# Four conditional residual layers with LoRA adapters and top-two expert gating

A Trainium2 kernel in raw Bass, and a series of changes to it. Each change is traced through the code, then its result is given.

The kernel first folds the shared weights into SBUF: the tensor engine multiplies the identity-augmented weight matrices into `M`, and the low-rank factors into `S` and into scratch rows in HBM. Each of these products runs on a high and a low float32r part, the high part written by ScalarE and the low part by VectorE. It then walks 16 blocks of 128 rows, two batch items each: `layer0` applies the per-item adapter, `nar` in `bank[4]` collects the narrow products, and the wide products collect in `bank[2 * s]` and `bank[2 * s + 1]`. ScalarE and VectorE each copy one half of the result to `ost[s]`, from which the sync engine stores it, while GpSimd prepares `BD` and the adapter columns of `S`. Every engine has its own program, and counting semaphores such as `s_y`, `s_yfree`, `s_st` and `s_dc` order them.

## The inputs

The reference program's inputs, by name, type and shape:

~~~text
x: float32 [32, 64, 1024]
itok_B_0_15: int32 [32]
itok_B_0_2: int32 [32]
itok_B_0_7: int32 [32]
L0_cond_weights: float32 [16, 64, 64]
L1_cond_W: float32 [1024, 1024]
L1_cond_lora_A: float32 [16, 1024, 16]
L1_cond_lora_B: float32 [16, 16, 1024]
L2_cond_W: float32 [1024, 1024]
L2_cond_lora_A: float32 [5, 1024, 32]
L2_cond_lora_B_w: float32 [1024, 32]
L3_cond_W: float32 [1024, 1024]
L3_cond_Wr: float32 [8, 1024]
L3_cond_A: float32 [8, 16, 1024]
L3_cond_B: float32 [8, 1024, 16]
~~~

## The kernel

This version passes the check below.

~~~python
from contextlib import ExitStack
import concourse.bass as bass
from concourse import mybir
F32 = mybir.dt.float32
F32R = mybir.dt.float32r
I32 = mybir.dt.int32
U32 = mybir.dt.uint32
ALU = mybir.AluOpType
ACT = mybir.ActivationFunctionType
P = 128
BANK = 512
LANG_BIAS = 5.0
SCALE2 = 16 / 32
SCALE3 = 32.0 / 16.0
def cond_resid_kernel(nc, x, idx_adapter, idx_labeler, idx_language, w0, w1, a1, b1, w2, a2, b2, w3, wr, a3, b3, out):
    B, T, D = x.shape
    NA, _, R1 = a1.shape
    NL, _, R2 = a2.shape
    E, R3, _ = a3.shape
    K = D // P
    PER = P // T
    NB = B // PER
    assert PER == 2 and K == 8 and D == 2 * BANK and E * R3 == P and NB % 2 == 0
    ER = E * R3
    C3 = ER + E
    A2C = NL * R2
    EC = C3 + A2C
    SC = EC + PER * R1
    XC = D + EC
    SEG1 = 3 * R1
    SEG2 = 3 * R2
    NROW = K + NA * R1 // P
    WIDTH = [BANK, BANK, EC]
    ACC_A = 3 * (K + 1)
    ACC_B = 3 * NROW
    def f32(ap):
        return ap.bitcast(F32)
    def above(engine, semaphore, value):
        if not isinstance(value, int) or value > 0:
            engine.wait_ge(semaphore, value)
    def held(engine, value):
        if isinstance(value, int):
            return value
        register = engine.alloc_register()
        engine.reg_mov(register, value)
        return engine.snap(register)
    BASE = 16512
    X0, Y0, Z0 = BASE, BASE + 65536, BASE + 150016
    R0 = Z0 + 37376
    V0 = R0 + 3 * 4096
    Q0 = V0 + 8192
    def at(name, shape, dtype, offset):
        return nc.alloc_sbuf_tensor_at(name, shape, dtype, offset=offset)
    def pair(name, shape, offset):
        size = 4
        for n in shape[1:]:
            size *= n
        return at(name + "_hi", shape, F32R, offset), at(name + "_lo", shape, F32R, offset + size)
    W2S = pair("w2s", [P, K, D], X0)
    M = pair("m", [P, K, D], X0)
    EX = [pair("e0", [P, K, BANK], Y0), pair("e1", [P, K, BANK], Y0 + 32768),
          pair("e2", [P, K, EC], Y0 + 65536)]
    G = [pair("g0", [P, K, BANK], Y0 + 32768), pair("g1", [P, K, BANK], Z0),
         pair("g2", [P, K, C3], Y0)]
    W1T = [pair("w1t0", [P, K, P], Z0), pair("w1t1", [P, K, P], Z0 + 8192)]
    S = pair("s", [P, K, SC], Z0 + 16384)
    raw = [at(f"raw{n}", [P, D], F32, R0 + 4096 * n) for n in range(3)]
    b1stage = pair("b1stage", [P, BANK], R0 + 8192)
    a1raw = at("a1raw", [P, NA, K * R1], F32, V0)
    B2X = pair("b2x", [P, K, 3 * R2], V0)
    q = [Q0]
    def small(name, shape, dtype=F32):
        size = 4
        for n in shape[1:]:
            size *= n
        t = at(name, shape, dtype, q[0])
        q[0] += -(-size // 32) * 32
        return t
    ident = small("ident", [P, P])
    b2stage = small("b2stage", [SEG2, BANK], F32R)
    idx_a = small("idx_a", [1, B], I32)
    idx_l = small("idx_l", [1, B], I32)
    lang = small("lang", [P, B], I32)
    langf = small("langf", [P, NB])
    iota = small("iota", [P, E])
    bias = small("bias", [P, NB, E])
    h2f = small("h2f", [P, R2])
    lg = small("lg", [P, E])
    top = small("top", [P, 8])
    topi = small("topi", [P, 8], U32)
    topf = small("topf", [P, 2])
    ex = small("ex", [P, 1])
    den = small("den", [P, 1])
    gw = small("gw", [P, 2])
    gm = small("gm", [P, 2, E])
    gate = small("gate", [P, E])
    assert q[0] <= 229344
    q[0] = Y0
    XS = (small("xs_hi", [P, K, P], F32R), small("xs_lo", [P, K, P], F32R))
    XT = [(small(f"xt{s}_hi", [P, K, P], F32R), small(f"xt{s}_lo", [P, K, P], F32R)) for s in range(2)]
    b1s = [small(f"b1s{s}", [2 * SEG1, XC], F32R) for s in range(2)]
    b2s = small("b2s", [SEG2, D + C3], F32R)
    ost = [small(f"ost{s}", [P, D]) for s in range(2)]
    bdraw = [small(f"bdraw{s}", [P, P]) for s in range(2)]
    bdsum = small("bdsum", [P, P])
    BD = (small("bd_hi", [P, P], F32R), small("bd_lo", [P, P], F32R))
    h1c = small("h1c", [P, 2 * SEG1], F32R)
    h1T = small("h1T", [2 * SEG1, P], F32R)
    h2c = small("h2c", [P, 3, R2], F32R)
    h2T = small("h2T", [SEG2, P], F32R)
    gh = small("gh", [P, E, R3])
    GHT = (small("ght_hi", [P, P], F32R), small("ght_lo", [P, P], F32R))
    b3raw = small("b3raw", [P, E, K * R3])
    b3p = small("b3p", [P, K, ER])
    B3 = (small("b3_hi", [P, D], F32R), small("b3_lo", [P, D], F32R))
    assert q[0] <= Z0
    with ExitStack() as ctx:
        bank = [ctx.enter_context(nc.psum_tensor(f"bank{n}", [P, BANK], F32)) for n in range(8)]
        def sem(name):
            return ctx.enter_context(nc.semaphore(name))
        b1scr = nc.dram_tensor("b1scr", (NA, 3, R1, XC), F32).ap()
        b2scr = nc.dram_tensor("b2scr", (SEG2, D + C3), F32).ap()
        s_idx = sem("s_idx")
        s_raw = [sem(f"s_raw{n}") for n in range(3)]
        s_free = [sem(f"s_free{n}") for n in range(3)]
        s_a2 = [sem(f"s_a2{n}") for n in range(2)]
        s_a1 = sem("s_a1")
        s_id = sem("s_id")
        s_cst = sem("s_cst")
        s_diag = sem("s_diag")
        s_sh = sem("s_sh")
        s_sl = sem("s_sl")
        s_tp = sem("s_tp")
        s_th = sem("s_th")
        s_tl = sem("s_tl")
        s_acc = sem("s_acc")
        s_acch = sem("s_acch")
        s_accl = sem("s_accl")
        s_b2st = sem("s_b2st")
        s_b1st = sem("s_b1st")
        s_bdz = sem("s_bdz")
        s_w0 = [sem(f"s_w0{n}") for n in range(2)]
        s_b1s = [sem(f"s_b1s{n}") for n in range(2)]
        s_b2s = sem("s_b2s")
        s_b3 = sem("s_b3")
        s_b3p = sem("s_b3p")
        s_b3t = sem("s_b3t")
        s_b3h = sem("s_b3h")
        s_b3l = sem("s_b3l")
        s_bd = sem("s_bd")
        s_bdc = sem("s_bdc")
        s_a1g = sem("s_a1g")
        s_a1c = sem("s_a1c")
        s_z = sem("s_z")
        s_xh = sem("s_xh")
        s_l0 = sem("s_l0")
        s_xth = sem("s_xth")
        s_xtl = sem("s_xtl")
        s_small = sem("s_small")
        s_h1c = sem("s_h1c")
        s_h2c = sem("s_h2c")
        s_ht = sem("s_ht")
        s_hts = sem("s_hts")
        s_ghl = sem("s_ghl")
        s_dc = sem("s_dc")
        s_top = sem("s_top")
        s_ex = sem("s_ex")
        s_gh = sem("s_gh")
        s_y = sem("s_y")
        s_yfree = [sem("s_yfree0"), sem("s_yfree1")]
        s_st = [sem(f"s_st{n}") for n in range(2)]
        w1rows = w1.rearrange("(p k) o -> k p o", k=K)
        b1rows = b1.rearrange("(n a) r o -> n (a r) o", n=NROW - K)
        items = [("a3", 0), ("wr", 0), ("b2", 0)] + [("w2", k) for k in range(K)] + [("w3", k) for k in range(K)] \
            + [("a2", 0), ("a2", 1)]
        A2SPLIT = [range(0, 3), range(3, NL)]
        TG_W3 = 3
        TG_W1 = TG_W3 + 2 * K
        place = {it: n % 3 for n, it in enumerate(items)}
        landed, read_out = {}, {}
        arrived, freed = [0, 0, 0], [0, 0, 0]
        for it in items:
            s = place[it]
            if it[0] != "a2":
                arrived[s] += 1
                landed[it] = (s_raw[s], 16 * arrived[s])
            if it[0] in ("a3", "wr", "w3"):
                read_out[it] = (s_tp, {"a3": 2, "wr": 3, "w3": TG_W3 + 2 * it[1] + 2}[it[0]])
            else:
                freed[s] += 1
                read_out[it] = (s_free[s], freed[s])
        W1IN = arrived
        XIN = [arrived[s] + NROW // 2 for s in range(2)]
        XOUT = freed[:2]
        ACC_ORDER = [2, 0, 1]
        def acc_bank(n):
            return bank[n % 6] if n < ACC_A else bank[(n - ACC_A) % 6]
        xrows = x.rearrange("(n s) t d -> n (s t) d", s=PER)
        orows = out.rearrange("(n s) t d -> n (s t) d", s=PER)
        block = ctx.enter_context(nc.Block())
        @block.sync
        def _(sp):
            def load(it):
                s, n = place[it], items.index(it)
                if n >= 3:
                    sp.wait_ge(*read_out[items[n - 3]])
                kind, n = it
                if kind == "a2":
                    dst = raw[s][:, 0:3 * K * R2].rearrange("p (l k r) -> p l k r", l=3, k=K)
                    n = it[1]
                    for m, l in enumerate(A2SPLIT[n]):
                        sp.dma_start(dst[:, m], a2[l].rearrange("(k p) r -> p k r", p=P)).then_inc(s_a2[n], 16)
                    return
                dst, src = raw[s][:, :], None
                if kind == "a3":
                    src = a3.rearrange("e r d -> (e r) d")
                elif kind == "wr":
                    dst, src = raw[s][0:E, :], wr
                elif kind == "b2":
                    dst, src = raw[s][:, 0:K * R2].rearrange("p (k r) -> p k r", k=K), b2.rearrange("(k p) r -> p k r", p=P)
                elif kind == "w2":
                    src = w2[n * P:(n + 1) * P, :]
                elif kind == "w3":
                    src = w3[n * P:(n + 1) * P, :]
                sp.dma_start(dst, src).then_inc(s_raw[s], 16)
            for it in items[:3]:
                load(it)
            sp.dma_start(idx_a[:, :], idx_adapter.rearrange("(a n) -> a n", a=1)).then_inc(s_idx, 16)
            sp.dma_start(idx_l[:, :], idx_labeler.rearrange("(a n) -> a n", a=1)).then_inc(s_idx, 16)
            sp.dma_start(lang[:, :], idx_language.partition_broadcast(P)).then_inc(s_idx, 16)
            for it in items[3:]:
                load(it)
            def load_rows(u, before, src):
                sp.wait_ge(*before)
                sp.dma_start(raw[u][:, :], src).then_inc(s_raw[u], 16)
            for u in range(2):
                load_rows(u, read_out[items[len(items) - 3 + u]], w1rows[u])
            sp.wait_ge(s_acc, ACC_A)
            sp.dma_start(a1raw[:, :, :], a1.rearrange("a (p k) r -> p a (k r)", k=K)).then_inc(s_a1, 16)
            with sp.Fori(1, K // 2) as i:
                for u in range(2):
                    load_rows(u, (s_tp, TG_W1 + 2 * (2 * i + u - 1)), w1rows[bass.ds(2 * i + u, 1)].rearrange("a p o -> (a p) o"))
            for u in range(2):
                load_rows(u, (s_tp, TG_W1 + 2 * (K + u - 1)), b1rows[u])
            for u in range(2):
                load_rows(u, (s_tp, TG_W1 + 2 * (NROW + u - 1)), xrows[u])
            sp.wait_ge(s_acc, ACC_A + ACC_B)
            sp.wait_ge(s_idx, 48)
            sp.wait_ge(s_bdz, 2)
            def adapter(n):
                return sp.value_load(idx_a[0:1, bass.ds(n, 1)], min_val=0, max_val=NA - 1)
            def load_w0(b, s):
                for h in range(PER):
                    a = adapter(PER * b + h)
                    sp.dma_start(bdraw[s][h * T:(h + 1) * T, h * T:(h + 1) * T],
                                 w0[bass.ds(a, 1)].rearrange("a c d -> (a c) d")).then_inc(s_w0[s], 16)
            def load_b1s(b, s):
                for h in range(PER):
                    a = adapter(PER * b + h)
                    sp.dma_start(f32(b1s[s][h * SEG1:(h + 1) * SEG1, :]),
                                 b1scr[bass.ds(a, 1)].rearrange("a s r c -> (a s r) c")).then_inc(s_b1s[s], 16)
            load_w0(0, 0)
            sp.wait_ge(s_b1st, 16 * 3 * 3 * (NROW - K))
            load_b1s(0, 0)
            sp.wait_ge(s_b2st, 16 * 3)
            sp.dma_start(f32(b2s[:, :]), b2scr).then_inc(s_b2s, 16)
            sp.dma_start(b3raw[:, :, :], b3.rearrange("e (p k) r -> p e (k r)", k=K)).then_inc(s_b3, 16)
            load_w0(1, 1)
            load_b1s(1, 1)
            def block_io(i, s, last):
                b = 2 * i + s
                if not last:
                    sp.wait_ge(s_free[s], i + XOUT[s] + 1)
                    sp.dma_start(raw[s][:, :], xrows[bass.ds(b + 2, 1)].rearrange("a t d -> (a t) d")).then_inc(s_raw[s], 16)
                    sp.wait_ge(s_bd, b + 1)
                    load_w0(b + 2, s)
                sp.wait_ge(s_yfree[0], b + 1)
                sp.wait_ge(s_yfree[1], b + 1)
                if last:
                    sp.dma_start(orows[b], ost[s][:, :]).then_inc(s_st[s], 16)
                else:
                    sp.dma_start(orows[bass.ds(b, 1)].rearrange("a t d -> (a t) d"), ost[s][:, :]).then_inc(s_st[s], 16)
                if not last:
                    load_b1s(b + 2, s)
            for s in range(2):
                block_io(0, s, False)
            with sp.Fori(1, NB // 2 - 1) as i:
                for s in range(2):
                    block_io(i, s, False)
            for s in range(2):
                block_io(NB // 2 - 1, s, True)
            for s in range(2):
                sp.wait_ge(s_st[s], 16 * (NB // 2))
        @block.gpsimd
        def _(pool):
            nc.gpsimd.memset(ident[:, :], 0.0).then_inc(s_id, 1)
            pool.wait_ge(s_id, 1)
            nc.gpsimd.affine_select(out=ident[:, :], in_=ident[:, :], compare_op=ALU.not_equal, fill=1.0,
                                    base=0, pattern=[[-1, P]], channel_multiplier=1).then_inc(s_id, 1)
            for m, c in enumerate(ACC_ORDER):
                w = C3 if c == 2 else BANK
                pool.wait_ge(s_accl, (K + 1) * (m + 1))
                pool.dma_start(b2scr[:, BANK * c:BANK * c + w], f32(b2stage[:, 0:w])).then_inc(s_b2st, 16)
            for n in range(K, NROW):
                rows = b1scr[(n - K) * P // R1:(n - K + 1) * P // R1]
                for c in range(3):
                    pool.wait_ge(s_accl, ACC_A + 3 * n + c + 1)
                    for seg, half in enumerate((0, 1, 0)):
                        pool.dma_start(rows[:, seg, :, BANK * c:BANK * c + WIDTH[c]],
                                       f32(b1stage[half][:, 0:WIDTH[c]])).then_inc(s_b1st, 16)
            pool.wait_ge(s_acc, ACC_A + ACC_B)
            for s in range(2):
                nc.gpsimd.memset(bdraw[s][:, :], 0.0).then_inc(s_bdz, 1)
            pool.wait_ge(s_idx, 48)
            pool.wait_ge(s_a1, 16)
            def diagonal(i, s):
                b = 2 * i + s
                pool.wait_ge(s_w0[s], 32 * i + 32)
                above(pool, s_l0, 2 * b)
                nc.gpsimd.tensor_tensor(bdsum[:, :], bdraw[s][:, :], ident[:, :], ALU.add).then_inc(s_bdc, 1)
                value = held(pool, 2 * b + 1)
                pool.wait_ge(s_id, 2)
                pool.wait_ge(s_bdc, value)
                nc.gpsimd.tensor_copy(BD[0][:, :], bdsum[:, :]).then_inc(s_bdc, 1)
                pool.wait_ge(s_bdc, 2 * b + 2)
                nc.gpsimd.tensor_tensor(BD[1][:, :], bdsum[:, :], f32(BD[0][:, :]), ALU.subtract).then_inc(s_bd, 1)
            def adapters(b):
                a = [pool.value_load(idx_a[0:1, bass.ds(PER * b + h, 1)], min_val=0, max_val=NA - 1) for h in range(PER)]
                a1_of = [a1raw[:, bass.ds(n, 1), :].rearrange("p a (k r) -> p (a k) r", k=K) for n in a]
                free, there = held(pool, 3 * b), held(pool, 2 * b + 2)
                pool.wait_ge(s_id, 2)
                above(pool, s_small, free)
                for h in range(PER):
                    lo, hi = EC + h * R1, EC + (h + 1) * R1
                    nc.gpsimd.tensor_copy(S[0][:, :, lo:hi], a1_of[h]).then_inc(s_a1c, 1)
                pool.wait_ge(s_id, 2)
                pool.wait_ge(s_a1c, there)
                for h in range(PER):
                    lo, hi = EC + h * R1, EC + (h + 1) * R1
                    nc.gpsimd.tensor_tensor(S[1][:, :, lo:hi], a1_of[h], f32(S[0][:, :, lo:hi]), ALU.subtract).then_inc(s_a1g, 1)
            pool.wait_ge(s_bdz, 2)
            diagonal(0, 0)
            adapters(0)
            diagonal(0, 1)
            adapters(1)
            diagonal(1, 0)
            adapters(2)
            diagonal(1, 1)
            with pool.Fori(1, NB // 2 - 1) as i:
                adapters(2 * i + 1)
                diagonal(i + 1, 0)
                adapters(2 * i + 2)
                diagonal(i + 1, 1)
            adapters(NB - 1)
        @block.scalar
        def _(act):
            def split_hi(dst, src, landed_at):
                act.wait_ge(*landed_at)
                nc.scalar.activation(dst, src, ACT.Copy).then_inc(s_sh, 1)
            def turn_hi(g, dst, src):
                act.wait_ge(s_tp, g + 1)
                nc.scalar.activation(dst, src, ACT.Copy).then_inc(s_th, 1)
            def turned_w3(g):
                rb, h = divmod(g - TG_W3, 2)
                c, r = divmod(rb, BANK // P)
                return G[c], (slice(4 * h, 4 * h + 4), slice(r * P, (r + 1) * P))
            for g in range(2):
                turn_hi(g, G[2][0][:, 4 * g:4 * g + 4, 0:ER], bank[6 + g % 2].rearrange("p (k n) -> p k n", k=4))
            turn_hi(2, G[2][0][:, :, ER:C3], bank[6][:, 0:K * E].rearrange("p (k n) -> p k n", k=K))
            s = place[("b2", 0)]
            split_hi(B2X[0][:, :, :].rearrange("p k (m r) -> p k m r", m=3),
                     raw[s][:, 0:K * R2].rearrange("p (k m r) -> p k m r", k=K, m=1).to_broadcast([P, K, 3, R2]),
                     landed[("b2", 0)])
            for k in range(K):
                split_hi(W2S[0][:, k, :], raw[place[("w2", k)]][:, :], (s_diag, k + 1))
            n = 0
            for m, c in enumerate(ACC_ORDER):
                w = C3 if c == 2 else BANK
                for ob in range(K + 1):
                    if m < 2 and ob > 0:
                        g = TG_W3 + K * m + ob - 1
                        dst, (ks, cs) = turned_w3(g)
                        turn_hi(g, dst[0][:, ks, cs], bank[6 + g % 2].rearrange("p (k n) -> p k n", k=4))
                    if m == 2 and ob in (1, 2):
                        a2_hi = A2SPLIT[ob - 1]
                        act.wait_ge(s_a2[ob - 1], 16 * len(a2_hi))
                        lo = C3 + R2 * a2_hi[0]
                        nc.scalar.activation(EX[2][0][:, :, lo:lo + R2 * len(a2_hi)].rearrange("p k (l r) -> p l k r", r=R2),
                                             raw[place[("a2", ob - 1)]][:, 0:len(a2_hi) * K * R2].rearrange(
                                                 "p (l k r) -> p l k r", k=K, r=R2), ACT.Copy).then_inc(s_sh, 1)
                    if ob == K and m > 0:
                        act.wait_ge(s_b2st, 16 * m)
                    act.wait_ge(s_acc, n + 1)
                    if ob < K:
                        nc.scalar.activation(EX[c][0][:, ob, 0:w], acc_bank(n)[:, 0:w], ACT.Copy).then_inc(s_acch, 1)
                    else:
                        nc.scalar.activation(b2stage[:, 0:w], acc_bank(n)[0:SEG2, 0:w], ACT.Copy).then_inc(s_acch, 1)
                    n += 1
            def turn_rows(i, u):
                for h in range(2):
                    g = TG_W1 + 2 * (2 * i + u) + h
                    if h == 0:
                        act.wait_ge(s_acc, ACC_A + 3 * (2 * i + u - 1) if not isinstance(i, int) or i > 0 else ACC_A)
                    act.wait_ge(s_tp, g + 1)
                    nc.scalar.activation(W1T[u][0][:, 4 * h:4 * h + 4, :],
                                         bank[6 + (TG_W1 + h) % 2].rearrange("p (k n) -> p k n", k=4), ACT.Copy).then_inc(s_th, 1)
            def rows_hi(i, u, lora):
                for c in range(3):
                    n = ACC_A + 3 * (2 * i + u) + c
                    act.wait_ge(s_id, 2)
                    act.wait_ge(s_acc, n + 1)
                    src = acc_bank(ACC_A + 3 * u + c)[:, 0:WIDTH[c]]
                    if lora:
                        done = 9 * (u if i == K // 2 else 0) + 3 * c
                        if done:
                            act.wait_ge(s_b1st, 16 * done)
                        dst = b1stage[0][:, 0:WIDTH[c]]
                    elif c < 2:
                        dst = M[0][:, bass.ds(2 * i + u, 1), BANK * c:BANK * (c + 1)].rearrange("p a n -> p (a n)")
                    else:
                        dst = S[0][:, bass.ds(2 * i + u, 1), 0:EC].rearrange("p a n -> p (a n)")
                    nc.scalar.activation(dst, src, ACT.Copy).then_inc(s_acch, 1)
            turn_rows(0, 0)
            turn_rows(0, 1)
            rows_hi(0, 0, False)
            with act.Fori(1, K // 2) as i:
                turn_rows(i, 0)
                rows_hi(i - 1, 1, False)
                turn_rows(i, 1)
                rows_hi(i, 0, False)
            turn_rows(K // 2, 0)
            rows_hi(K // 2 - 1, 1, False)
            turn_rows(K // 2, 1)
            rows_hi(K // 2, 0, True)
            rows_hi(K // 2, 1, True)
            def x_hi(i, s):
                b = 2 * i + s
                act.wait_ge(s_raw[s], 16 * i + 16 * (XIN[s] + 1))
                above(act, s_l0, 2 * b)
                nc.scalar.activation(XS[0][:, :, :], raw[s].rearrange("t (p k) -> t k p", k=K), ACT.Copy).then_inc(s_xh, 1)
            def xt_hi(b, s):
                for h in range(2):
                    act.wait_ge(s_l0, 2 * b + h + 1)
                    nc.scalar.activation(XT[s][0][:, 4 * h:4 * h + 4, :],
                                         bank[5 + h].rearrange("p (k n) -> p k n", k=4), ACT.Copy).then_inc(s_xth, 1)
            def block_hi(i, s, last):
                b = 2 * i + s
                t = bank[7]
                if not last:
                    x_hi(i + s, 1 - s)
                act.wait_ge(s_ht, 3 * b + 1)
                nc.scalar.activation(h1T[:, :], t[0:2 * SEG1, 0:P], ACT.Copy).then_inc(s_hts, 1)
                if not last:
                    above(act, s_y, 2 * b)
                    xt_hi(b + 1, 1 - s)
                act.wait_ge(s_ht, 3 * b + 2)
                nc.scalar.activation(h2T[:, :], t[0:SEG2, P:2 * P], ACT.Copy).then_inc(s_hts, 1)
                act.wait_ge(s_top, b + 1)
                nc.scalar.activation(ex[:, :], top[:, 0:1], ACT.Exp, bias=top[:, 1:2], scale=-1.0).then_inc(s_ex, 1)
                act.wait_ge(s_ht, 3 * b + 3)
                nc.scalar.activation(GHT[0][:, :], t[:, 2 * P:3 * P], ACT.Copy).then_inc(s_hts, 1)
                act.wait_ge(s_y, 2 * b + 1)
                above(act, s_st[s], 16 * i)
                nc.scalar.activation(ost[s][:, 0:BANK], bank[2 * s][:, :], ACT.Copy).then_inc(s_yfree[0], 1)
            act.wait_ge(s_acc, ACC_A + ACC_B)
            x_hi(0, 0)
            xt_hi(0, 0)
            for h in range(2):
                act.wait_ge(s_b3t, h + 1)
                nc.scalar.activation(B3[0].rearrange("q (p k) -> q k p", k=K)[:, 4 * h:4 * h + 4, :],
                                           bank[2 + h].rearrange("p (k n) -> p k n", k=4), ACT.Copy).then_inc(s_b3h, 1)
            for s in range(2):
                block_hi(0, s, False)
            with act.Fori(1, NB // 2 - 1) as i:
                for s in range(2):
                    block_hi(i, s, False)
            block_hi(NB // 2 - 1, 0, False)
            block_hi(NB // 2 - 1, 1, True)
        @block.vector
        def _(dve):
            V = nc.vector
            def lo(dst, src, hi, signal):
                V.tensor_tensor(dst, src, f32(hi), ALU.subtract).then_inc(signal, 1)
            for e in range(E):
                V.memset(iota[:, e:e + 1], float(e)).then_inc(s_cst, 1)
            dve.wait_ge(s_idx, 48)
            for h in range(PER):
                ts = slice(h * T, (h + 1) * T)
                V.tensor_copy(langf[ts, :], lang[ts, :].rearrange("p (t h) -> p h t", h=PER)[:, h, :]).then_inc(s_cst, 1)
            dve.wait_ge(s_cst, E + 2)
            V.tensor_tensor(bias[:, :, :], langf[:, :].unsqueeze(2).to_broadcast([P, NB, E]),
                            iota[:, :].unsqueeze(1).to_broadcast([P, NB, E]), ALU.is_equal).then_inc(s_cst, 1)
            dve.wait_ge(s_cst, E + 3)
            V.tensor_scalar(bias[:, :, :], bias[:, :, :], LANG_BIAS, None, ALU.mult).then_inc(s_cst, 1)
            dve.wait_ge(s_id, 2)
            def turn_lo(g, dst, hi, src):
                dve.wait_ge(s_th, g + 1)
                lo(dst, src, hi, s_tl)
            def add_identity(it):
                kind, n = it
                dve.wait_ge(*landed[it])
                blk = raw[place[it]][:, n * P:(n + 1) * P]
                V.tensor_tensor(blk, blk, ident[:, :], ALU.add).then_inc(s_diag, 1)
            for g in range(2):
                ks = slice(4 * g, 4 * g + 4)
                turn_lo(g, G[2][1][:, ks, 0:ER], G[2][0][:, ks, 0:ER], bank[6 + g % 2].rearrange("p (k n) -> p k n", k=4))
            turn_lo(2, G[2][1][:, :, ER:C3], G[2][0][:, :, ER:C3], bank[6][:, 0:K * E].rearrange("p (k n) -> p k n", k=K))
            s = place[("b2", 0)]
            dve.wait_ge(s_sh, 1)
            V.tensor_tensor(B2X[1][:, :, :].rearrange("p k (m r) -> p k m r", m=3),
                            raw[s][:, 0:K * R2].rearrange("p (k m r) -> p k m r", k=K, m=1).to_broadcast([P, K, 3, R2]),
                            f32(B2X[0][:, :, :]).rearrange("p k (m r) -> p k m r", m=3), ALU.subtract).then_inc(s_free[s], 1)
            for k in range(K):
                add_identity(("w2", k))
                dve.wait_ge(s_sh, k + 2)
                s = place[("w2", k)]
                lo(W2S[1][:, k, :], raw[s][:, :], W2S[0][:, k, :], s_free[s])
            n = 0
            for m, c in enumerate(ACC_ORDER):
                w = C3 if c == 2 else BANK
                for ob in range(K + 1):
                    if m < 2 and ob > 0:
                        g = TG_W3 + K * m + ob - 1
                        rb, h = divmod(g - TG_W3, 2)
                        cc, r = divmod(rb, BANK // P)
                        ks, cs = slice(4 * h, 4 * h + 4), slice(r * P, (r + 1) * P)
                        turn_lo(g, G[cc][1][:, ks, cs], G[cc][0][:, ks, cs], bank[6 + g % 2].rearrange("p (k n) -> p k n", k=4))
                    if m < 2 and ob in (0, 2, 4, 6):
                        add_identity(("w3", 4 * m + ob // 2))
                    if m == 2 and ob in (1, 2):
                        ls = A2SPLIT[ob - 1]
                        s = place[("a2", ob - 1)]
                        dve.wait_ge(s_sh, 1 + K + ob)
                        at_, sz = C3 + R2 * ls[0], R2 * len(ls)
                        lo(EX[2][1][:, :, at_:at_ + sz].rearrange("p k (l r) -> p l k r", r=R2),
                           raw[s][:, 0:len(ls) * K * R2].rearrange("p (l k r) -> p l k r", k=K, r=R2),
                           EX[2][0][:, :, at_:at_ + sz].rearrange("p k (l r) -> p l k r", r=R2), s_free[s])
                    dve.wait_ge(s_acch, n + 1)
                    if ob < K:
                        lo(EX[c][1][:, ob, 0:w], acc_bank(n)[:, 0:w], EX[c][0][:, ob, 0:w], s_accl)
                    else:
                        mid = slice(R2, 2 * R2)
                        lo(b2stage[mid, 0:w], acc_bank(n)[mid, 0:w], b2stage[mid, 0:w], s_accl)
                    n += 1
            def identity_rows(i, u):
                dve.wait_ge(s_raw[u], 16 * i + 16 * (W1IN[u] + 1))
                blk = raw[u].rearrange("q (p k) -> q k p", k=K)[:, bass.ds(2 * i + u, 1), :].rearrange("q a p -> q (a p)")
                V.tensor_tensor(blk, blk, ident[:, :], ALU.add).then_inc(s_diag, 1)
            def turn_rows(i, u):
                for h in range(2):
                    dve.wait_ge(s_th, TG_W1 + 2 * (2 * i + u) + h + 1)
                    ks = slice(4 * h, 4 * h + 4)
                    lo(W1T[u][1][:, ks, :], bank[6 + (TG_W1 + h) % 2].rearrange("p (k n) -> p k n", k=4), W1T[u][0][:, ks, :], s_tl)
            def rows_lo(i, u, lora):
                for c in range(3):
                    n = ACC_A + 3 * (2 * i + u) + c
                    dve.wait_ge(s_acch, n + 1)
                    src = acc_bank(ACC_A + 3 * u + c)[:, 0:WIDTH[c]]
                    if lora:
                        hi, dst = b1stage[0][:, 0:WIDTH[c]], b1stage[1][:, 0:WIDTH[c]]
                    elif c < 2:
                        hi, dst = [M[z][:, bass.ds(2 * i + u, 1), BANK * c:BANK * (c + 1)].rearrange("p a n -> p (a n)") for z in range(2)]
                    else:
                        hi, dst = [S[z][:, bass.ds(2 * i + u, 1), 0:EC].rearrange("p a n -> p (a n)") for z in range(2)]
                    lo(dst, src, hi, s_accl)
            identity_rows(0, 0)
            turn_rows(0, 0)
            identity_rows(0, 1)
            turn_rows(0, 1)
            with dve.Fori(1, K // 2) as i:
                identity_rows(i, 0)
                rows_lo(i - 1, 0, False)
                turn_rows(i, 0)
                identity_rows(i, 1)
                rows_lo(i - 1, 1, False)
                turn_rows(i, 1)
            rows_lo(K // 2 - 1, 0, False)
            turn_rows(K // 2, 0)
            rows_lo(K // 2 - 1, 1, False)
            turn_rows(K // 2, 1)
            rows_lo(K // 2, 0, True)
            rows_lo(K // 2, 1, True)
            def x_lo(b_half, s):
                dve.wait_ge(s_xh, 2 * b_half + s + 1)
                lo(XS[1][:, :, :], raw[s].rearrange("t (p k) -> t k p", k=K), XS[0][:, :, :], s_free[s])
            def xt_lo(b, s):
                for h in range(2):
                    dve.wait_ge(s_xth, 2 * b + h + 1)
                    ks = slice(4 * h, 4 * h + 4)
                    lo(XT[s][1][:, ks, :], bank[5 + h].rearrange("p (k n) -> p k n", k=4), XT[s][0][:, ks, :], s_xtl)
            STEPS = 14
            def block_lo(i, s, last):
                b = 2 * i + s
                nar = bank[4]
                done = [0]
                def then(ins):
                    ins.then_inc(s_dc, 1)
                    done[0] += 1
                def hold():
                    dve.wait_ge(s_dc, STEPS * b + done[0])
                if not last:
                    x_lo(i + s, 1 - s)
                dve.wait_ge(s_small, 3 * b + 1)
                for h in range(PER):
                    ts, at_ = slice(h * T, (h + 1) * T), EC + h * R1
                    then(V.tensor_copy(h1c[ts, h * SEG1:h * SEG1 + 2 * R1].rearrange("p (m r) -> p m r", m=2),
                                       nar[ts, at_:at_ + R1].unsqueeze(1).to_broadcast([T, 2, R1])))
                dve.wait_ge(s_dc, STEPS * b + 2)
                for h in range(PER):
                    ts, at_ = slice(h * T, (h + 1) * T), EC + h * R1
                    lo(h1c[ts, h * SEG1 + 2 * R1:(h + 1) * SEG1], nar[ts, at_:at_ + R1], h1c[ts, h * SEG1:h * SEG1 + R1], s_h1c)
                if not last:
                    xt_lo(b + 1, 1 - s)
                lab = [dve.value_load(idx_l[0:1, bass.ds(PER * b + h, 1)], min_val=0, max_val=NL - 1) for h in range(PER)]
                dve.wait_ge(s_id, 2)
                dve.wait_ge(s_small, 3 * b + 2)
                for h in range(PER):
                    ts = slice(h * T, (h + 1) * T)
                    then(V.tensor_scalar(h2f[ts, :], nar[ts, bass.ds(lab[h] * R2 + C3, R2)], SCALE2, None, ALU.mult))
                hold()
                then(V.tensor_copy(h2c[:, 0:2, :], h2f[:, :].unsqueeze(1).to_broadcast([P, 2, R2])))
                hold()
                lo(h2c[:, 2, :], h2f[:, :], h2c[:, 0, :], s_h2c)
                dve.wait_ge(s_small, 3 * b + 3)
                then(V.tensor_tensor(lg[:, :], nar[:, ER:C3], bias[:, bass.ds(b, 1), :].rearrange("p a e -> p (a e)"), ALU.add))
                logits_there = held(dve, STEPS * b + done[0])
                dve.wait_ge(s_id, 2)
                dve.wait_ge(s_dc, logits_there)
                V.max(top[:, :], lg[:, :]).then_inc(s_top, 1)
                dve.wait_ge(s_id, 2)
                dve.wait_ge(s_top, b + 1)
                then(V.max_index(topi[:, :], top[:, :], lg[:, :]))
                hold()
                then(V.tensor_copy(topf[:, :], topi[:, 0:2]))
                dve.wait_ge(s_ex, b + 1)
                then(V.tensor_scalar(den[:, :], ex[:, :], 1.0, 1.0 / SCALE3, ALU.add, ALU.mult))
                hold()
                then(V.reciprocal(gw[:, 0:1], den[:, :]))
                hold()
                then(V.tensor_tensor(gw[:, 1:2], gw[:, 0:1], ex[:, :], ALU.mult))
                hold()
                for m in range(2):
                    then(V.tensor_scalar(gm[:, m, :], iota[:, :], topf[:, m:m + 1], gw[:, m:m + 1], ALU.is_equal, ALU.mult))
                hold()
                then(V.tensor_tensor(gate[:, :], gm[:, 0, :], gm[:, 1, :], ALU.add))
                hold()
                V.tensor_tensor(gh[:, :, :], nar[:, 0:ER].rearrange("p (e r) -> p e r", e=E),
                                gate[:, :].unsqueeze(2).to_broadcast([P, E, R3]), ALU.mult).then_inc(s_gh, 1)
                assert done[0] == STEPS, done
                dve.wait_ge(s_hts, 3 * b + 3)
                lo(GHT[1][:, :], bank[7][:, 2 * P:3 * P], GHT[0][:, :], s_ghl)
                dve.wait_ge(s_y, 2 * b + 2)
                above(dve, s_st[s], 16 * i)
                V.tensor_copy(ost[s][:, BANK:], bank[2 * s + 1][:, :]).then_inc(s_yfree[1], 1)
            dve.wait_ge(s_acc, ACC_A + ACC_B)
            V.memset(f32(h1c[:, :]), 0.0).then_inc(s_z, 1)
            x_lo(0, 0)
            dve.wait_ge(s_b3, 16)
            V.tensor_copy(b3p[:, :, :].rearrange("p k (e r) -> p k e r", e=E),
                          b3raw[:, :, :].rearrange("p e (k r) -> p k e r", k=K)).then_inc(s_b3p, 1)
            xt_lo(0, 0)
            for h in range(2):
                dve.wait_ge(s_b3h, h + 1)
                dst, hi = [B3[z].rearrange("q (p k) -> q k p", k=K)[:, 4 * h:4 * h + 4, :] for z in (1, 0)]
                lo(dst, bank[2 + h].rearrange("p (k n) -> p k n", k=4), hi, s_b3l)
            dve.wait_ge(s_z, 1)
            dve.wait_ge(s_cst, E + 4)
            for s in range(2):
                block_lo(0, s, False)
            with dve.Fori(1, NB // 2 - 1) as i:
                for s in range(2):
                    block_lo(i, s, False)
            block_lo(NB // 2 - 1, 0, False)
            block_lo(NB // 2 - 1, 1, True)
        @block.tensor
        def _(pe):
            TERMS = ((0, 0), (0, 1), (1, 0))
            pe.wait_ge(s_id, 2)
            pe.wait_ge(*landed[("a3", 0)])
            r = raw[place[("a3", 0)]]
            for g in range(2):
                for k in range(4):
                    ins = nc.tensor.transpose(bank[6 + g][:, k * P:(k + 1) * P], r[:, (4 * g + k) * P:(4 * g + k + 1) * P], ident[:, :])
                ins.then_inc(s_tp, 1)
            pe.wait_ge(*landed[("wr", 0)])
            pe.wait_ge(s_tl, 1)
            sw = place[("wr", 0)]
            for k in range(K):
                ins = nc.tensor.transpose(bank[6][:, k * E:(k + 1) * E], raw[sw][0:E, k * P:(k + 1) * P], ident[0:E, 0:E])
            ins.then_inc(s_tp, 1)
            def turn_w3(g):
                rb, h = divmod(g - TG_W3, 2)
                s = place[("w3", rb)]
                pe.wait_ge(s_tl, g - 1)
                pe.wait_ge(s_diag, K + rb + 1)
                for k in range(4):
                    ins = nc.tensor.transpose(bank[6 + g % 2][:, k * P:(k + 1) * P],
                                              raw[s][:, (4 * h + k) * P:(4 * h + k + 1) * P], ident[:, :])
                ins.then_inc(s_tp, 1)
            n = 0
            for m, c in enumerate(ACC_ORDER):
                w = C3 if c == 2 else BANK
                for ob in range(K + 1):
                    if m < 2 and ob > 0:
                        turn_w3(TG_W3 + K * m + ob - 1)
                    if ob == 0:
                        pe.wait_ge(s_tl, (TG_W3, TG_W3 + K, TG_W3 + 2 * K)[m])
                    if n >= 6:
                        pe.wait_ge(s_accl, n - 5)
                    first = True
                    for k in range(K):
                        if n == 0:
                            pe.wait_ge(*read_out[("w2", k)])
                        for a, b in TERMS:
                            lhs = W2S[a][:, k, ob * P:(ob + 1) * P] if ob < K else B2X[a][:, k, :]
                            rows = slice(0, P) if ob < K else slice(0, SEG2)
                            ins = nc.tensor.matmul(acc_bank(n)[rows, 0:w], lhs, G[c][b][:, k, 0:w],
                                                   start=first, stop=(k == K - 1 and (a, b) == TERMS[-1]))
                            first = False
                    ins.then_inc(s_acc, 1)
                    n += 1
            def turn_rows(i, u, lora):
                for h in range(2):
                    g = TG_W1 + 2 * (2 * i + u) + h
                    pe.wait_ge(s_tl, g - 1)
                    if h == 0 and lora:
                        pe.wait_ge(s_raw[u], 16 * (W1IN[u] + i + 1))
                    elif h == 0:
                        pe.wait_ge(s_diag, 2 * K + 2 * i + u + 1)
                    t = bank[6 + (TG_W1 + h) % 2]
                    for k in range(4):
                        ins = nc.tensor.transpose(t[:, k * P:(k + 1) * P], raw[u][:, (4 * h + k) * P:(4 * h + k + 1) * P], ident[:, :])
                    ins.then_inc(s_tp, 1)
            def rows(i, u):
                for c in range(3):
                    n = ACC_A + 3 * (2 * i + u) + c
                    if c == 0:
                        pe.wait_ge(s_tl, TG_W1 + 2 * (2 * i + u) + 2)
                    pe.wait_ge(s_accl, n - 2 if isinstance(i, int) and i + u == 0 else n - 5)
                    first = True
                    for k in range(K):
                        for a, b in TERMS:
                            ins = nc.tensor.matmul(acc_bank(ACC_A + 3 * u + c)[:, 0:WIDTH[c]], W1T[u][a][:, k, :], EX[c][b][:, k, :],
                                                   start=first, stop=(k == K - 1 and (a, b) == TERMS[-1]))
                            first = False
                    ins.then_inc(s_acc, 1)
            turn_rows(0, 0, False)
            turn_rows(0, 1, False)
            for it in items[-2:]:
                pe.wait_ge(*read_out[it])
            pe.wait_ge(s_accl, ACC_A)
            rows(0, 0)
            with pe.Fori(1, K // 2) as i:
                turn_rows(i, 0, False)
                rows(i - 1, 1)
                turn_rows(i, 1, False)
                rows(i, 0)
            turn_rows(K // 2, 0, True)
            rows(K // 2 - 1, 1)
            turn_rows(K // 2, 1, True)
            rows(K // 2, 0)
            rows(K // 2, 1)
            def layer0(i, s):
                b = 2 * i + s
                pe.wait_ge(s_free[s], i + XOUT[s] + 1)
                pe.wait_ge(s_bd, b + 1)
                above(pe, s_xtl, 2 * b)
                for h in range(2):
                    for k in range(4):
                        for a, z in TERMS:
                            ins = nc.tensor.matmul(bank[5 + h][:, k * P:(k + 1) * P], XS[a][:, 4 * h + k, :], BD[z][:, :],
                                                   start=(a, z) == TERMS[0], stop=(a, z) == TERMS[-1])
                    ins.then_inc(s_l0, 1)
            def block_products(i, s, last):
                b = 2 * i + s
                nar, t = bank[4], bank[7]
                xt = XT[s]
                pe.wait_ge(s_xtl, 2 * b + 2)
                pe.wait_ge(s_a1g, 2 * b + 2)
                above(pe, s_gh, b)
                for k in range(K):
                    for a, z in TERMS:
                        ins = nc.tensor.matmul(nar[:, 0:SC], xt[a][:, k, :], S[z][:, k, :], start=(k == 0 and (a, z) == TERMS[0]),
                                               stop=(k == K - 1 and (a, z) == TERMS[-1]), skip_group_check=True)
                ins.then_inc(s_small, 1)
                if not last:
                    layer0(i + s, 1 - s)
                wide = [(c, k, a, z) for k in range(K) for a, z in TERMS for c in range(2)]
                def run(lo_, hi_):
                    for c, k, a, z in wide[lo_:hi_]:
                        nc.tensor.matmul(bank[2 * s + c][:, :], xt[a][:, k, :], M[z][:, k, c * BANK:(c + 1) * BANK],
                                         start=(k == 0 and (a, z) == TERMS[0]), stop=False, skip_group_check=True)
                above(pe, s_yfree[0], b - 1)
                above(pe, s_yfree[1], b - 1)
                run(0, 2)
                pe.wait_ge(s_h1c, 2 * b + 2)
                above(pe, s_ghl, b)
                nc.tensor.transpose(t[0:2 * SEG1, 0:P], f32(h1c[:, :]), ident[:, :]).then_inc(s_ht, 1)
                run(2, 9)
                pe.wait_ge(s_hts, 3 * b + 1)
                pe.wait_ge(s_b1s[s], 32 * i + 32)
                nc.tensor.matmul(nar[:, 0:EC], h1T[:, :], b1s[s][:, D:XC], start=False, stop=True,
                                 skip_group_check=True).then_inc(s_small, 1)
                run(9, 16)
                pe.wait_ge(s_h2c, b + 1)
                nc.tensor.transpose(t[0:SEG2, P:2 * P], f32(h2c[:, :, :]).rearrange("p m r -> p (m r)"), ident[:, :]).then_inc(s_ht, 1)
                run(16, 21)
                pe.wait_ge(s_hts, 3 * b + 2)
                nc.tensor.matmul(nar[:, 0:C3], h2T[:, :], b2s[:, D:D + C3], start=False, stop=True,
                                 skip_group_check=True).then_inc(s_small, 1)
                run(21, 44)
                pe.wait_ge(s_gh, b + 1)
                nc.tensor.transpose(t[:, 2 * P:3 * P], gh[:, :, :].rearrange("p e r -> p (e r)"), ident[:, :]).then_inc(s_ht, 1)
                run(44, 48)
                for c in range(2):
                    cols = slice(c * BANK, (c + 1) * BANK)
                    nc.tensor.matmul(bank[2 * s + c][:, :], h1T[:, :], b1s[s][:, cols], start=False, stop=False, skip_group_check=True)
                    nc.tensor.matmul(bank[2 * s + c][:, :], h2T[:, :], b2s[:, cols], start=False, stop=False, skip_group_check=True)
                pe.wait_ge(s_ghl, b + 1)
                for c in range(2):
                    cols = slice(c * BANK, (c + 1) * BANK)
                    for a, z in TERMS:
                        ins = nc.tensor.matmul(bank[2 * s + c][:, :], GHT[a][:, :], B3[z][:, cols], start=False,
                                               stop=(a, z) == TERMS[-1], skip_group_check=True)
                    ins.then_inc(s_y, 1)
            layer0(0, 0)
            pe.wait_ge(s_b3p, 1)
            for h in range(2):
                for k in range(4):
                    ins = nc.tensor.transpose(bank[2 + h][:, k * P:(k + 1) * P], b3p[:, 4 * h + k, :], ident[:, :])
                ins.then_inc(s_b3t, 1)
            pe.wait_ge(s_b3l, 2)
            pe.wait_ge(s_b2s, 16)
            for s in range(2):
                block_products(0, s, False)
            with pe.Fori(1, NB // 2 - 1) as i:
                for s in range(2):
                    block_products(i, s, False)
            block_products(NB // 2 - 1, 0, False)
            block_products(NB // 2 - 1, 1, True)
_INS = ["x", "itok_B_0_15", "itok_B_0_2", "itok_B_0_7", "L0_cond_weights", "L1_cond_W", "L1_cond_lora_A", "L1_cond_lora_B",
        "L2_cond_W", "L2_cond_lora_A", "L2_cond_lora_B_w", "L3_cond_W", "L3_cond_Wr", "L3_cond_A", "L3_cond_B"]
_OUTS = [((32, 64, 1024), "float32")]
def kernel(**inputs):
    import numpy as _np
    import concourse.bacc as _bacc
    from concourse import mybir as _mybir
    from concourse.bass_utils import run_bass_kernel_spmd as _run
    nc = _bacc.Bacc("TRN2", target_bir_lowering=False, num_devices=1)
    arrays, args = {}, []
    for name in _INS:
        a = _np.ascontiguousarray(inputs[name])
        arrays[f"in_{name}_dram"] = a
        args.append(nc.dram_tensor(f"in_{name}_dram", a.shape, _mybir.dt.from_np(a.dtype), kind="ExternalInput").ap())
    for i, (shape, dtype) in enumerate(_OUTS):
        dt = _mybir.dt.from_np(_np.dtype(dtype))
        args.append(nc.dram_tensor(f"out_{i}_dram", shape, dt, kind="ExternalOutput").ap())
    cond_resid_kernel(nc, *args)
    r = _run(nc, [arrays], core_ids=[0])
    return r.results[0]["out_0_dram"]
~~~

## The check

Each version is built for the chip and then run in the instruction-level simulator with its race detector on. The run must end, and the outputs must be finite and agree with the reference within bounds. A version can fail by a data race (a PSUM bank conflict among them), a semaphore race, a deadlock, NaN or inf, wrong values, a read of memory that it has not written, or a refusal by the build. The simulator fills memory that was never written with NaN and refuses most reads of bytes that still belong to an earlier tile.

## Change 1, to the kernel above

~~~diff
--- before.py
+++ after.py
@@ -790,11 +790,11 @@
                     for c, k, a, z in wide[lo_:hi_]:
                         nc.tensor.matmul(bank[2 * s + c][:, :], xt[a][:, k, :], M[z][:, k, c * BANK:(c + 1) * BANK],
                                          start=(k == 0 and (a, z) == TERMS[0]), stop=False, skip_group_check=True)
-                above(pe, s_yfree[0], b - 1)
-                above(pe, s_yfree[1], b - 1)
+                pe.wait_ge(s_yfree[0], b)
+                pe.wait_ge(s_yfree[1], b)
                 run(0, 2)
                 pe.wait_ge(s_h1c, 2 * b + 2)
-                above(pe, s_ghl, b)
+                pe.wait_ge(s_ghl, b)
                 nc.tensor.transpose(t[0:2 * SEG1, 0:P], f32(h1c[:, :]), ident[:, :]).then_inc(s_ht, 1)
                 run(2, 9)
                 pe.wait_ge(s_hts, 3 * b + 1)
@@ -831,9 +831,7 @@
                 ins.then_inc(s_b3t, 1)
             pe.wait_ge(s_b3l, 2)
             pe.wait_ge(s_b2s, 16)
-            for s in range(2):
-                block_products(0, s, False)
-            with pe.Fori(1, NB // 2 - 1) as i:
+            with pe.Fori(0, NB // 2 - 1) as i:
                 for s in range(2):
                     block_products(i, s, False)
             block_products(NB // 2 - 1, 0, False)
~~~

The change moves the tensor engine's first pass of `block_products` into a `Fori` that starts at 0 and makes its waits on `s_yfree` and `s_ghl` plain, with `s_yfree` now awaited at `b`. Two things are to be checked: whether both `s_yfree` semaphores can reach `b` without tensor work issued after the wait, and whether every wait in the loop's first pass can be met.

ScalarE's copy into `ost` adds one to `s_yfree[0]` per block and VectorE's adds one to `s_yfree[1]`, so `b` means that blocks 0 to b-1 are copied. The copies of block b-1 wait for `s_y` at 2b-1 and 2b, both given by the last matmuls of block b-1, and for the store of block b-3. Ahead of them the two engines need `s_ht` and `s_small` of block b-1 and `layer0` of block b, and the tensor engine issues all of these inside block b-1. Nothing they need lies behind the wait in block b. The count `b` also contains b-1, which covers the last use of these banks, block b-2.

In the first pass block 0 asks `s_yfree` and `s_ghl` for 0, and `above` on a register asks `s_gh` for 0. Its `layer0` for block 1 asks `s_xtl` for 2, which `xt_lo(0, 0)` gives, and `s_b1s[0]` at 32 comes from two loads made before the loop. Block 1 asks `s_yfree` and `s_ghl` for 1, which block 0's work supplies. Indices 0 to 6 cover blocks 0 to 13, and the two calls after the loop cover 14 and 15.

Verdict: it passes the check.

Result: the version passed the check.

## Change 2, to the kernel above

~~~diff
--- before.py
+++ after.py
@@ -650,7 +650,7 @@
                 dve.wait_ge(s_hts, 3 * b + 3)
                 lo(GHT[1][:, :], bank[7][:, 2 * P:3 * P], GHT[0][:, :], s_ghl)
                 dve.wait_ge(s_y, 2 * b + 2)
-                above(dve, s_st[s], 16 * i)
+                dve.wait_ge(s_st[s], 16 * i)
                 V.tensor_copy(ost[s][:, BANK:], bank[2 * s + 1][:, :]).then_inc(s_yfree[1], 1)
             dve.wait_ge(s_acc, ACC_A + ACC_B)
             V.memset(f32(h1c[:, :]), 0.0).then_inc(s_z, 1)
@@ -665,9 +665,8 @@
                 lo(dst, bank[2 + h].rearrange("p (k n) -> p k n", k=4), hi, s_b3l)
             dve.wait_ge(s_z, 1)
             dve.wait_ge(s_cst, E + 4)
-            for s in range(2):
-                block_lo(0, s, False)
-            with dve.Fori(1, NB // 2 - 1) as i:
+            V.memset(gate[:, 0:1], 0.0).then_inc(s_yfree[1], 1)
+            with dve.Fori(0, NB // 2 - 1) as i:
                 for s in range(2):
                     block_lo(i, s, False)
             block_lo(NB // 2 - 1, 0, False)
~~~

The change starts the vector engine's block loop at 0 and adds, before it, a memset of a `gate` column that increments `s_yfree[1]`. Two things are to be checked: whether `s_yfree[1]` at `b + 1` in `block_io` means that block `b`'s upper half of `ost[s]` is written, and whether `s_yfree[1]` at `b - 1` in `block_products` means that `bank[2 * s + 1]` has been read out.

For block 0, `block_io` waits for `s_yfree[0]` and `s_yfree[1]` at 1 and then issues a DMA that reads all 1024 columns of `ost[0]`. The memset of `gate[:, 0:1]` already brings `s_yfree[1]` to 1 with no output copied. Of the two copies, only ScalarE's copy of columns 0 to 511 must come first, and it needs `s_y` at 1.

VectorE's copy into `ost[s][:, BANK:]` waits for `s_y` at 2 and for `s_st[0]` at 16 * 0 = 0, a count that holds before the store has read anything. The store does not wait for the copy, and the copy does not wait for the store, so the write of columns 512 to 1023 races with the read.

In `block_products`, b-1 now stands for copies of blocks 0 to b-3, one short of block b-2, whose sum lies in `bank[2 * s + 1]`. There `above(pe, s_gh, b)` still helps: `gh` of block b-1 follows that copy in VectorE's strict FIFO queue. The fault at `ost[0]` stands, and on a chip the upper half of a block can be stored stale.

Verdict: it fails with a data race.

Result: the version failed with a data race.

~~~text
RaceCondition: Single-core race (core 0)
WRITE(ost0_106) without proper synchronization with prior op READ(ost0_106) that updates s_st0 to 16, but this WRITE only waited on s_st0 >= 0. The prior op is SDMA packets on HWDGE queue of SP (qSPDynamicHW) engines 0,1,2,3,4,5,6,7,8,9,10,11,12,13,14,15 (#53 on engine 0).
Prior Instruction I-371 :  SP DMACopy wait:S[s_yfree1]>=1 out=[dt.float32@out_0_dram_set:[[1024, 128], [1, 1024]]] in=[dt.float32@ost0_106_set:[[1024, 128], [1, 1024]]] queue=qSPDynamicHW mode=Copy oob_is_err=True cce_op=AluOpType.bypass single_packet=False ant_dge_precooked=True  update:S[s_st0]+=16
Current Instruction I-2040 : DVE TensorCopy wait:S[s_st0]>=R[DVE_tmp_2037] out=[dt.float32@ost0_106_set+512:[[1024, 128], [1, 512]]] in=[dt.float32@bank1_set:[[512, 128], [1, 512]]]  update:S[s_yfree1]++1
~~~

## Change 3, on top of change 1

~~~diff
--- before.py
+++ after.py
@@ -316,7 +316,7 @@
             def diagonal(i, s):
                 b = 2 * i + s
                 pool.wait_ge(s_w0[s], 32 * i + 32)
-                above(pool, s_l0, 2 * b)
+                pool.wait_ge(s_l0, 2 * b)
                 nc.gpsimd.tensor_tensor(bdsum[:, :], bdraw[s][:, :], ident[:, :], ALU.add).then_inc(s_bdc, 1)
                 value = held(pool, 2 * b + 1)
                 pool.wait_ge(s_id, 2)
@@ -329,7 +329,7 @@
                 a1_of = [a1raw[:, bass.ds(n, 1), :].rearrange("p a (k r) -> p (a k) r", k=K) for n in a]
                 free, there = held(pool, 3 * b), held(pool, 2 * b + 2)
                 pool.wait_ge(s_id, 2)
-                above(pool, s_small, free)
+                pool.wait_ge(s_small, free)
                 for h in range(PER):
                     lo, hi = EC + h * R1, EC + (h + 1) * R1
                     nc.gpsimd.tensor_copy(S[0][:, :, lo:hi], a1_of[h]).then_inc(s_a1c, 1)
@@ -342,11 +342,7 @@
             diagonal(0, 0)
             adapters(0)
             diagonal(0, 1)
-            adapters(1)
-            diagonal(1, 0)
-            adapters(2)
-            diagonal(1, 1)
-            with pool.Fori(1, NB // 2 - 1) as i:
+            with pool.Fori(0, NB // 2 - 1) as i:
                 adapters(2 * i + 1)
                 diagonal(i + 1, 0)
                 adapters(2 * i + 2)
@@ -436,7 +432,7 @@
             def x_hi(i, s):
                 b = 2 * i + s
                 act.wait_ge(s_raw[s], 16 * i + 16 * (XIN[s] + 1))
-                above(act, s_l0, 2 * b)
+                act.wait_ge(s_l0, 2 * b)
                 nc.scalar.activation(XS[0][:, :, :], raw[s].rearrange("t (p k) -> t k p", k=K), ACT.Copy).then_inc(s_xh, 1)
             def xt_hi(b, s):
                 for h in range(2):
@@ -451,7 +447,7 @@
                 act.wait_ge(s_ht, 3 * b + 1)
                 nc.scalar.activation(h1T[:, :], t[0:2 * SEG1, 0:P], ACT.Copy).then_inc(s_hts, 1)
                 if not last:
-                    above(act, s_y, 2 * b)
+                    act.wait_ge(s_y, 2 * b)
                     xt_hi(b + 1, 1 - s)
                 act.wait_ge(s_ht, 3 * b + 2)
                 nc.scalar.activation(h2T[:, :], t[0:SEG2, P:2 * P], ACT.Copy).then_inc(s_hts, 1)
@@ -764,7 +760,7 @@
                 b = 2 * i + s
                 pe.wait_ge(s_free[s], i + XOUT[s] + 1)
                 pe.wait_ge(s_bd, b + 1)
-                above(pe, s_xtl, 2 * b)
+                pe.wait_ge(s_xtl, 2 * b)
                 for h in range(2):
                     for k in range(4):
                         for a, z in TERMS:
@@ -777,7 +773,7 @@
                 xt = XT[s]
                 pe.wait_ge(s_xtl, 2 * b + 2)
                 pe.wait_ge(s_a1g, 2 * b + 2)
-                above(pe, s_gh, b)
+                pe.wait_ge(s_gh, b)
                 for k in range(K):
                     for a, z in TERMS:
                         ins = nc.tensor.matmul(nar[:, 0:SC], xt[a][:, k, :], S[z][:, k, :], start=(k == 0 and (a, z) == TERMS[0]),
~~~

The change replaces guarded waits on the GpSimd, scalar and tensor engines by plain ones and folds four unrolled GpSimd calls into a `Fori` that starts at 0. Two things are to be checked: whether the folded loop runs each `adapters` and `diagonal` call once and in the order needed, and whether each plain wait, including those at zero, asks for a count its producer can reach by then.

The loop takes `i` from 0 to 6 and runs `adapters(2 * i + 1)`, `diagonal(i + 1, 0)`, `adapters(2 * i + 2)`, `diagonal(i + 1, 1)`. At 0 these are `adapters(1)`, block 2's `diagonal`, `adapters(2)` and block 3's `diagonal`, the four removed calls in their order. With `diagonal(0, 0)`, `adapters(0)`, `diagonal(0, 1)` ahead and `adapters(NB - 1)` behind, blocks 0 to 15 each get both calls once.

For block 0 the plain waits on `s_l0`, `s_small`, `s_y`, `s_xtl` and `s_gh` ask for 0, and no earlier block's use of these buffers exists to protect.

Above zero, `diagonal` and `x_hi` of block b ask `s_l0` for 2b, given by `layer0` of blocks 0 to b-1. `adapters(1)` asks `s_small` for 3, block 0's three increments; the `layer0` for block 1 among that work needs `s_bd` at 2, which `diagonal(0, 1)` has already supplied. `block_hi` asks `s_y` for 2b, two per earlier block; `layer0` asks `s_xtl` for 2b, and `block_products` asks `s_gh` for b. Every producer belongs to an earlier block.

Verdict: it passes the check.

Result: the version passed the check.

## Change 4, on top of change 3

~~~diff
--- before.py
+++ after.py
@@ -35,9 +35,6 @@
     ACC_B = 3 * NROW
     def f32(ap):
         return ap.bitcast(F32)
-    def above(engine, semaphore, value):
-        if not isinstance(value, int) or value > 0:
-            engine.wait_ge(semaphore, value)
     def held(engine, value):
         if isinstance(value, int):
             return value
@@ -274,17 +271,15 @@
                     sp.dma_start(raw[s][:, :], xrows[bass.ds(b + 2, 1)].rearrange("a t d -> (a t) d")).then_inc(s_raw[s], 16)
                     sp.wait_ge(s_bd, b + 1)
                     load_w0(b + 2, s)
-                sp.wait_ge(s_yfree[0], b + 1)
-                sp.wait_ge(s_yfree[1], b + 1)
+                sp.wait_ge(s_yfree[0], b + 2)
+                sp.wait_ge(s_yfree[1], b + 2)
                 if last:
                     sp.dma_start(orows[b], ost[s][:, :]).then_inc(s_st[s], 16)
                 else:
                     sp.dma_start(orows[bass.ds(b, 1)].rearrange("a t d -> (a t) d"), ost[s][:, :]).then_inc(s_st[s], 16)
                 if not last:
                     load_b1s(b + 2, s)
-            for s in range(2):
-                block_io(0, s, False)
-            with sp.Fori(1, NB // 2 - 1) as i:
+            with sp.Fori(0, NB // 2 - 1) as i:
                 for s in range(2):
                     block_io(i, s, False)
             for s in range(2):
@@ -456,18 +451,17 @@
                 act.wait_ge(s_ht, 3 * b + 3)
                 nc.scalar.activation(GHT[0][:, :], t[:, 2 * P:3 * P], ACT.Copy).then_inc(s_hts, 1)
                 act.wait_ge(s_y, 2 * b + 1)
-                above(act, s_st[s], 16 * i)
+                act.wait_ge(s_st[s], 16 * i)
                 nc.scalar.activation(ost[s][:, 0:BANK], bank[2 * s][:, :], ACT.Copy).then_inc(s_yfree[0], 1)
             act.wait_ge(s_acc, ACC_A + ACC_B)
             x_hi(0, 0)
             xt_hi(0, 0)
             for h in range(2):
                 act.wait_ge(s_b3t, h + 1)
-                nc.scalar.activation(B3[0].rearrange("q (p k) -> q k p", k=K)[:, 4 * h:4 * h + 4, :],
+                ins = nc.scalar.activation(B3[0].rearrange("q (p k) -> q k p", k=K)[:, 4 * h:4 * h + 4, :],
                                            bank[2 + h].rearrange("p (k n) -> p k n", k=4), ACT.Copy).then_inc(s_b3h, 1)
-            for s in range(2):
-                block_hi(0, s, False)
-            with act.Fori(1, NB // 2 - 1) as i:
+            nc.scalar.activation(ex[:, :], ident[:, 0:1], ACT.Copy).then_inc(s_yfree[0], 1)
+            with act.Fori(0, NB // 2 - 1) as i:
                 for s in range(2):
                     block_hi(i, s, False)
             block_hi(NB // 2 - 1, 0, False)
@@ -646,7 +640,7 @@
                 dve.wait_ge(s_hts, 3 * b + 3)
                 lo(GHT[1][:, :], bank[7][:, 2 * P:3 * P], GHT[0][:, :], s_ghl)
                 dve.wait_ge(s_y, 2 * b + 2)
-                above(dve, s_st[s], 16 * i)
+                dve.wait_ge(s_st[s], 16 * i)
                 V.tensor_copy(ost[s][:, BANK:], bank[2 * s + 1][:, :]).then_inc(s_yfree[1], 1)
             dve.wait_ge(s_acc, ACC_A + ACC_B)
             V.memset(f32(h1c[:, :]), 0.0).then_inc(s_z, 1)
@@ -661,9 +655,8 @@
                 lo(dst, bank[2 + h].rearrange("p (k n) -> p k n", k=4), hi, s_b3l)
             dve.wait_ge(s_z, 1)
             dve.wait_ge(s_cst, E + 4)
-            for s in range(2):
-                block_lo(0, s, False)
-            with dve.Fori(1, NB // 2 - 1) as i:
+            V.memset(gate[:, 0:1], 0.0).then_inc(s_yfree[1], 1)
+            with dve.Fori(0, NB // 2 - 1) as i:
                 for s in range(2):
                     block_lo(i, s, False)
             block_lo(NB // 2 - 1, 0, False)
~~~

The change starts the sync, scalar and vector block loops at 0, primes both `s_yfree` semaphores through small writes to `ex` and `gate`, and raises the counts in `block_io` to `b + 2`. Two things are to be checked: whether the `s_yfree` counts still protect `ost` and the output banks, and whether the waits in `block_lo`, including that on `logits_there`, hold with a register index from 0.

Before its loop ScalarE writes `ex` and raises `s_yfree[0]` to 1; VectorE clears `gate[:, 0:1]` and raises `s_yfree[1]` to 1. Each later increment is one output copy on the same engine. `block_io` at b+2 therefore has b+1 copies behind it, so block b's two halves of `ost[s]` are in place before the DMA reads them. The next writer of that buffer, block b+2, waits for `s_st[s]` at 16 * (i + 1), which this store completes. The tensor engine's wait at `b` has b-1 copies behind it, reaching block b-2, the previous owner of its two output banks.

Inside the loop, `b` in `block_lo` is `2 * i + s` on a register, and `held` takes its register path, moving `STEPS * b + done[0]` on every pass. `done[0]` starts at 0 in each call and is 6 after the add into `lg`, so the waits before `V.max` are 6 and 20 in the first pass. Each call adds exactly 14 to `s_dc`, as the assert on `STEPS` requires. `s_st[s]` at 0 passes, with no store yet to protect.

Verdict: it passes the check.

Result: the version passed the check.
